# A change to a kernel

A Trainium2 kernel in raw Bass. Each change is traced through the code before it is run; then its result is given, and at the end why.

## The inputs

From the reference program:

~~~python
kernel_name = 'mk_perceiver_d2_seqx_r8_67aae6'
~~~

The reference program's inputs, by name, type and shape:

~~~text
x: float32 [1, 64, 128]
ctx_1024: float32 [1, 6272, 128]
mask_SxS2_ik0: int32 [64, 6272]
L0_xattn_W_q: float32 [128, 1024]
L0_xattn_W_k: float32 [128, 1024]
L0_xattn_W_v: float32 [128, 1024]
L0_xattn_W_o: float32 [1024, 128]
L0_attn_qkv: float32 [384, 128]
L0_attn_wo: float32 [128, 128]
L0_ffn_router_w: float32 [8, 128]
L0_ffn_gate_w: float32 [8, 512, 128]
L0_ffn_up_w: float32 [8, 512, 128]
L0_ffn_down_w: float32 [8, 128, 512]
L1_xattn_Wq: float32 [128, 1024]
L1_xattn_Wk: float32 [128, 1024]
L1_xattn_Wv: float32 [128, 1024]
L1_xattn_Wo: float32 [1024, 128]
L1_xattn_bo: float32 [128]
L1_attn_Wq: float32 [128, 128]
L1_attn_Wk: float32 [128, 128]
L1_attn_Wv: float32 [128, 128]
L1_attn_Wb: float32 [128, 4]
L1_attn_conv_w_q: float32 [128, 4]
L1_attn_conv_w_k: float32 [128, 4]
L1_attn_conv_w_v: float32 [128, 4]
L1_attn_fir_short_w: float32 [4, 32, 5]
L1_attn_fir_long_w: float32 [4, 32, 64]
L1_attn_mlp_w1: float32 [144, 128]
L1_attn_mlp_b1: float32 [128]
L1_attn_mlp_w2: float32 [128, 4]
L1_attn_mlp_b2: float32 [4]
L1_attn_logit_temp: float32 [1]
L1_attn_conv_res_logit: float32 [4]
L1_attn_rms_w: float32 [32]
L1_attn_Wo: float32 [128, 128]
L1_ffn_W_in: float32 [128, 512]
L1_ffn_b_in: float32 [512]
L1_ffn_W_out: float32 [512, 128]
L1_ffn_b_out: float32 [128]
~~~

## The kernel

This version passes the check below. Parts that the changes do not touch are left out, as marked.

~~~python
from contextlib import ExitStack
from functools import partial
import numpy as np
import concourse.bass as bass
from concourse import mybir
P = 128
S = 64
D = 128
H = 16
DK = 64
PAIRS = H // 2
NK = 6272
KT = NK // P
# ... lines 14 to 19 stand in the diff
FF = 512
FT = FF // P
PIECE = EXPERTS * FF // 2
AH, AD = 16, 8
DH, DD = 4, 32
FIR_S, FIR_L, TAPS = 5, 64, 4
LEVELS = 6
BRANCHES = [3, 0, 2, 1]
VALUE_BANKS = ((2, 1), (2, 1), (6, 4))
QK_BANKS = ((0, 1), (4, 5))
GATE_BANKS, DOWN_BANKS = (2, 3, 4, 5), (6, 7, 0, 1)
WARM = [0, 2, 6, 6, 6, 6]
FIR_AT = (18, 22, 27, 32, 37, 42, 47, 50)
FLOOR = 0.08
MASKED = -1e20
MASK_SLOTS = 6
# ... lines 36 to 42 left out
STEPS = CH * RT
BUFS, HALF_BUFS = 4, 5
PV_LAG, ADD_LAG = 5, 6
POOL_FROM = 4
TURN_BANKS, PV_BANKS = (4, 5), (6, 7)
# ... lines 48 to 53 left out
F16 = mybir.dt.float16
# ... lines 55 to 59 left out
for _name, _width in [("ident", P), ("ones", P), ("block32", P), ("later", S), ("upto", S), ("head8", AH),
# ... lines 61 to 72 left out
def constants():
# ... lines 74 to 79 left out
    put("ident", np.eye(P))
# ... lines 81 to 97 left out
def level_masks():
    t = np.zeros((P, LEVELS, S), np.float32)
    u, at = np.arange(P)[:, None] % S, np.arange(S)[None]
    for level in range(LEVELS):
        t[:, level, :] = ((u >> level) + 1 == (at >> level)) * ((at >> level) % 2 == 1)
    return t
def build(nc, dram):
    with ExitStack() as ctx:
        def sb(name, shape, dt=F32):
            return ctx.enter_context(nc.sbuf_tensor(name, shape, dt))
        sems = {}
        def sem(name):
            if name not in sems:
                sems[name] = ctx.enter_context(nc.semaphore(name))
            return sems[name]
        ps = ctx.enter_context(nc.psum_tensor("ps", [P, 8, 512], F32))
# ... lines 114 to 123 stand in the diff
        bound = sb("bound", [P, 2, 5])
        g_scale = sb("g_scale", [P, 2])
        descale = sb("descale", [P, 2])
        ch_scale = sb("ch_scale", [P, 1])
        ch_back = sb("ch_back", [P, 1])
        u_back = sb("u_back", [P, 1])
        shifted = sb("shifted", [P, CH * RT])
        wq = sb("wq", [P, H * DK])
        wkT = sb("wkT", [P, PAIRS, D])
        w_qT = wq[:].rearrange("p (j d) -> p j d", j=PAIRS)
        w_qk = (w_qT, wkT)
        wv = sb("wv", [P, H * DK])
        wo = sb("wo", [P, PAIRS, D])
        a_w = sb("a_w", [P, 4 * D])
        moe = sb("moe", [P, 3 * EXPERTS * FF])
        gateT, upT = moe[:, 0:EXPERTS * FF], moe[:, EXPERTS * FF:2 * EXPERTS * FF]
# ... lines 140 to 149 left out
        ident = C("ident")
        regions = [[moe, EXPERTS * FF, 3 * EXPERTS * FF], [ctxN, 0, KT * D]]
        def late(rows, *shape):
            n = int(np.prod(shape))
            region = next(g for g in regions if g[2] - g[1] >= n)
            v = region[0][0:rows, region[1]:region[1] + n]
            region[1] += n
            return v.rearrange("p (a b) -> p a b", a=shape[0]) if len(shape) > 1 else v
        stats6 = sb("stats6", [P, 6])
        mv = sb("mv", [P, 2])
        veps = sb("veps", [P, 1])
        rstd = sb("rstd", [P, 1])
        xn = sb("xn", [P, D])
        xnT = sb("xnT", [P, P])
        GT_parts = sb("GT_parts", [P, 2, RT * P], F16)
        probs = sb("probs", [P, 4, CK])
        scrap = probs[:, 2:4, :].rearrange("p b k -> p (b k)")
        probsT = sb("probsT", [P, BUFS, CK])
        halves = sb("halves", [P, HALF_BUFS, 2, CK], F16)
# ... lines 169 to 185 stand in the diff
        aqT = probsT[:, 1, 2 * D:3 * D]
        kexp = UT[:].rearrange("p r (a t) -> p (r a) t", a=2)
        sm = probs[:, 0, 0:8 * S].rearrange("p (h t) -> p h t", h=8)
        sm2 = probs[:, 1, 0:8 * S].rearrange("p (h t) -> p h t", h=8)
        smx = sb("smx", [P, 8])
        ssum = sb("ssum", [P, 8])
        PT = probsT[:, 0, 0:4 * P].rearrange("p (j c) -> p j c", j=4)
        rot1 = PT[:, 0:2, :].rearrange("p a b -> p (a b)")
        rot2 = PT[:, 2:4, :].rearrange("p a b -> p (a b)")
        o_s = sb("o_s", [S, D])
        oT = sb("oT", [P, 2, S])
        nlog = sb("nlog", [P, 1])
        eprob = sb("eprob", [P, EXPERTS])
        top8 = sb("top8", [P, 8])
        topi = sb("topi", [P, 8], U32)
# ... lines 201 to 277 left out
        def on_pe(L, n):
            return L == 0 and n % 4 == 3 or n >= STEPS - 3 or n == STEPS - 5
        def on_vector(L, n):
            if L == 0:
                return n in (0, 2) or 4 <= n < 30 and n % 4 == 1 or n == STEPS - 4
            return n % 4 == 3 or n in (0, 1, STEPS - 4)
        def steps_to(L, n):
            return [(l, m) for l in range(L + 1) for m in range(STEPS if l < L else n)]
# ... lines 286 to 291 left out
        def turn_banks(n):
            return {STEPS - 2: (0, 1), STEPS - 1: (2, 3)}.get(n, TURN_BANKS)
# ... lines 294 to 296 left out
            return halves[:, dma_index(L, n) % HALF_BUFS, :, :]
        def turned(L, n, ago=0):
            k = dma_index(L, n) - ago
            return sem(f"turned{k % HALF_BUFS}"), 16 * (k // HALF_BUFS + 1)
        @block.sync
        def _(sp):
            def load(name, dst, src):
                sp.dma_start(dst, dram[src]).then_inc(sem("ld_" + name), 16)
            load("x", x[:], "x")
            load("cst", cst[:], "cst")
            def load_mask(c):
                sp.dma_start(mask_raw(c), dram["mask"][:, c * CK:(c + 1) * CK]).then_inc(sem(f"ld_mask{c}"), 16)
            def load_experts(i):
                part = slice(i * PIECE, (i + 1) * PIECE)
                for name, at in (("gateT", 0), ("upT", 1), ("downT", 2)):
# ... lines 312 to 321 stand in the diff
                sp.wait_ge(*lower_of(L, n))
                if n >= BUFS:
                    sp.wait_ge(sem("pv_done"), L * STEPS + n - BUFS + 1)
                sp.dma_start_transpose(probsT_parts[:, n % BUFS, :, :].rearrange("p h (k r) -> p (h k) r", r=P),
                                       halves_of(L, n).rearrange("p h k -> p (h k)")).then_inc(turned(L, n)[0], 16)
            for c in range(CH):
                keys = slice(c * CK, (c + 1) * CK)
                sp.dma_start(ctxT_raw[:, keys], dram["ctxT"][:, keys]).then_inc(sem(f"ld_ctxT{c}"), 16)
            for c in range(4):
                load_mask(c)
            turn_ctx(0)
            for c in range(4, CH):
                load_mask(c)
            load("par", par[:], "par")
            for n in range(STEPS):
                turn(0, n)
                if n % RT == 3 and n // RT + 1 < CH:
# ... lines 339 to 342 left out
            sp.wait_ge(sem("ctxT_ready"), CH)
            sp.wait_ge(sem("mask_ready"), CH)
            load_experts(0)
            load_experts(1)
            sp.wait_ge(sem("y_ready"), 1)
            load("out1", wv[:], "wv1")
            load("out1", wo[:], "wo1")
            for n in range(STEPS):
# ... lines 351 to 355 left out
            sp.wait_ge(sem("result"), 1)
            sp.dma_start(dram["out"], out_s).then_inc(sem("stored"), 16)
            sp.wait_ge(sem("stored"), 16)
        def flash_pe(pe, L):
            base = L * STEPS
            def score(n):
                c, r, b = n // RT, n % RT, n % 2
                if n >= 2:
                    pe.wait_ge(sem("negmax_ready"), base + n - 1)
# ... lines 365 to 368 left out
                for h, (at, width) in enumerate(((0, 4 * P), (4 * P, CK - 4 * P))):
                    for g_part, c_part in ((0, 0), (0, 1), (1, 0)):
                        keys = 2 * c * CK + c_part * CK + at
                        ins = pe.matmul(ps[:, 2 * b + h, 0:width], GT_parts[:, g_part, r * P:(r + 1) * P],
                                        ctxT_parts[:, keys:keys + width], start=(g_part == 0 and c_part == 0),
                                        stop=(g_part == 1))
                ins.then_inc(sem("scores_ready"), 1)
            def turn(n):
                k = pe_index(L, n)
                pe.wait_ge(sem("exp_done"), base + n + 1)
                if k > 0 and n < STEPS - 2:
                    pe.wait_ge(sem("p_lower"), 2 * k)
                for t in range(TC):
                    ins = pe.transpose(ps[:, turn_banks(n)[t // 4], t % 4 * P:(t % 4 + 1) * P],
                                       probs[:, n % BUFS, t * P:(t + 1) * P], ident)
                    if t == 3:
                        ins.then_inc(sem("p_turned_lo"), 1)
                ins.then_inc(sem("p_turned_hi"), 1)
# ... lines 387 to 393 stand in the diff
                    pe.wait_ge(sem("p_upper"), 2 * pe_index(L, n) + 2)
# ... lines 395 to 405 stand in the diff
            score(1)
            for i in range(STEPS + PV_LAG):
                if i + 2 < STEPS:
                    score(i + 2)
                if 1 <= i < STEPS - 2 and on_pe(L, i - 1):
                    turn(i - 1)
                if i == STEPS + PV_LAG - 1:
                    turn_u_pe(pe, L, range(0, 4))
                if i >= PV_LAG:
                    pv(i - PV_LAG)
                else:
                    stay_warm(pe, 7, 2)
                if i == STEPS - 1:
                    turn(i - 2)
                if STEPS - 1 <= i <= STEPS:
                    turn(i - 1)
        def flash_act(act, L):
            base = L * STEPS
            def exps(n):
                if n >= RT:
                    act.wait_ge(sem("negmax_ready"), base + n + 1)
                    act.activation(alpha[:, n:n + 1], negmax[:, n:n + 1], ACT.Exp,
# ... lines 428 to 434 stand in the diff
                    act.wait_ge(*turned(L, n, HALF_BUFS))
                act.copy(halves_of(L, n)[:, 0, :], probs[:, n % BUFS, :]).then_inc(sem("upper_done"), 1)
            def turned_upper(n):
                k = pe_index(L, n)
                act.wait_ge(sem("p_turned_lo"), k + 1)
                if n >= BUFS:
                    act.wait_ge(sem("pv_done"), base + n - BUFS + 1)
                act.copy(probsT_parts[:, n % BUFS, 0, 0:4 * P], ps[:, turn_banks(n)[0], :]).then_inc(sem("p_upper"), 1)
                act.wait_ge(sem("p_turned_hi"), k + 1)
                act.copy(probsT_parts[:, n % BUFS, 0, 4 * P:CK],
                         ps[:, turn_banks(n)[1], 0:CK - 4 * P]).then_inc(sem("p_upper"), 1)
            for i in range(STEPS + 2):
                if i < STEPS:
                    exps(i)
                if i == 0:
                    upper(0)
                if 2 <= i <= STEPS and not on_pe(L, i - 1):
# ... lines 452 to 458 left out
        def flash_dve(dve, L, aside={}):
            base = L * STEPS
            def maximum(n):
                b = n % 2
                dve.wait_ge(sem("scores_ready"), base + n + 1)
# ... lines 464 to 467 left out
                        dve.wait_ge(sem("p_turned_hi"), pe_index(L, n - BUFS) + 1)
                    else:
                        dve.wait_ge(*lower_of(L, n - BUFS))
                if n >= RT:
                    dve.wait_ge(sem("negmax_ready"), base + n - RT + 1)
                if L == 0:
                    added = maskb[:, n // RT * CK:(n // RT + 1) * CK]
                else:
                    added = zero[:].broadcast_to([P, CK])
                scored = ps[:, 2 * b:2 * b + 2, :].rearrange("p h k -> p (h k)")[:, 0:CK]
                dve.tensor_tensor_reduce(out=probs[:, n % BUFS, :], in0=scored, in1=added,
                                         scale=descale[:, L:L + 1], scalar=negmax[:, n:n + 1], op0=ALU.add,
                                         op1=ALU.min, accum_out=negmax[:, n + RT:n + RT + 1]).then_inc(
                    sem("negmax_ready"), 1)
                dve.wait_ge(sem("negmax_ready"), base + n + 1)
# ... lines 483 to 503 stand in the diff
                    dve.tensor_tensor(probsT_parts[:, n % BUFS, 1, a:a + w], ps[:, turn_banks(n)[part], 0:w],
                                      probsT_parts[:, n % BUFS, 0, a:a + w], ALU.subtract).then_inc(sem("p_lower"), 1)
            for i in range(STEPS + ADD_LAG):
                if i < STEPS:
                    maximum(i)
                if i in aside:
                    aside[i]()
                if 2 <= i < STEPS + 2 and on_vector(L, i - 2) and not on_pe(L, i - 2):
                    lower(dve, L, i - 2)
                if 3 <= i < STEPS + 3 and on_pe(L, i - 3):
                    turned_lower(i - 3)
                if i >= ADD_LAG:
                    add(i - ADD_LAG)
                    if i - ADD_LAG >= (CH - 1) * RT:
                        invert((i - ADD_LAG) % RT)
        def channel_max_dve(dve, chunks):
            for c in chunks:
                dve.wait_ge(sem(f"ld_ctxT{c}"), 16)
                dve.tensor_reduce(ch_amax[:, c:c + 1], ctxT_raw[:, c * CK:(c + 1) * CK], AX, ALU.max,
                                  apply_absolute_value=True).then_inc(sem("ch_max"), 1)
        def channel_scales_dve(dve, seq):
            whole = ch_amax[:, CH + 1:CH + 2]
            dve.wait_ge(sem("ch_max"), CH)
            dve.wait_ge(sem("zeroed"), 1)
            seq(dve.tensor_reduce(whole, ch_amax[:, 0:CH + 1], AX, ALU.max))
# ... lines 529 to 532 left out
            seq(dve.reciprocal(ch_scale[:], whole))
# ... lines 534 to 537 left out
        def ctxT_first_dve(dve, half):
# ... lines 539 to 541 left out
            dve.scalar_tensor_tensor(ctxT_parts[:, CK + half * HALF:CK + (half + 1) * HALF], ctxT_raw[:, keys],
                                     ch_scale[:], ctxT_parts[:, keys], ALU.mult,
                                     ALU.subtract).then_inc(sem("ctxT_ready" if half else "ctxT_lower"), 1)
        def bound_dve(dve, seq, L, total):
            b = bound[:, L, :]
            seq(dve.tensor_copy(b[:, 0:3], total))
# ... lines 548 to 561 left out
        def descale_dve(dve, seq, L, kappa):
            seq(dve.reciprocal(descale[:, L:L + 1], kappa))
# ... lines 564 to 587 left out
        def stay_warm(pe, bank, k):
            for _ in range(k):
                pe.matmul(ps[:, bank, 0:P], ident, ident, start=True, stop=True)
        def norm_pe(pe, i):
# ... lines 592 to 594 left out
            if i < 4:
                pe.transpose(ps[:, 7, 0:P], xn[:], ident).then_inc(sem("ln_turned"), 1)
            else:
                pe.transpose(ps[:, 7, 0:S], xn[0:S, :], C("ident", slice(0, S))[:, 0:S]).then_inc(sem("ln_turned"), 1)
            if i < 5:
                stay_warm(pe, 2, 2)
        def fold_q_pe(pe, i, src):
            if i == 0:
                for j in range(PAIRS):
# ... lines 604 to 608 left out
                for swap in range(2):
                    for k in range(PAIRS // 2):
                        for par_ in range(2):
                            rows, half = slice(par_ * DK, (par_ + 1) * DK), par_ ^ swap
                            j, col = 4 * half + k, k * P + par_ * S
                            ins = pe.matmul(ps[:, 4 + half, col:col + S], wkT[rows, j, :], QT[rows, j, :],
                                            start=True, stop=True)
                            if swap == 0 and k == PAIRS // 2 - 1:
# ... lines 617 to 625 left out
            for half in range(2):
                for k in range(PAIRS // 2):
                    for par_ in range(2):
                        for side in range(2):
                            rows, col = slice(side * S, (side + 1) * S), k * P + par_ * S
                            ins = pe.matmul(ps[rows, 4 + half, col:col + S], w_qk[par_][:, 4 * half + k, rows],
                                            src[:, 0:S], start=True, stop=True)
                ins.then_inc(sem("g_ready"), 1)
        def fold_weights_pe(pe):
            for j in range(PAIRS):
# ... lines 636 to 646 left out
        def fold_q_dve(dve, seq, i):
# ... lines 648 to 661 left out
            if i == 2:
                dve.tensor_scalar(GT[:, 0:4, :].rearrange("p r c -> p (r c)"), ps[:, 4, :], DK ** -0.5, None,
                                  ALU.mult).then_inc(sem("g_copied"), 1)
                return
            seq(dve.tensor_scalar(GT_parts[:, 0, 0:4 * P], ps[:, 4, :], g_scale[:, i:i + 1], None, ALU.mult))
# ... lines 667 to 670 left out
        def g_lower_dve(dve, i, half):
# ... lines 672 to 674 left out
            dve.scalar_tensor_tensor(GT_parts[:, 1, cols], ps[:, 4 + half, :], g_scale[:, i:i + 1],
                                     GT_parts[:, 0, cols], ALU.mult, ALU.subtract).then_inc(sem("g_copied"), 1)
        def channel_sum_act(act, c):
            act.wait_ge(sem(f"ld_ctxT{c}"), 16)
            act.activation(probs[:, c // 4, :], ctxT_raw[:, c * CK:(c + 1) * CK], ACT.Abs,
                           accum_out=ch_amax[:, c:c + 1]).then_inc(sem("ch_max"), 1)
        def fold_q_act(act, i):
            if i == 0:
                loaded(act, "in0")
                act.activation(scrap[:, 0:PAIRS * D], wkT[:].rearrange("p j d -> p (j d)"), ACT.Square,
                               accum_out=squares[:, 0:1])
# ... lines 686 to 690 left out
                act.activation(scrap[:, PAIRS * D:PAIRS * D + PAIRS * S], QT.rearrange("p j s -> p (j s)"), ACT.Square,
                               accum_out=squares[:, 1:2]).then_inc(sem("squares"), 1)
                channel_sum_act(act, 4)
                act.wait_ge(sem("ch_scale"), 1)
                act.activation(ctxT_parts[:, 0:CK], ctxT_raw[:, 0:CK], ACT.Copy,
                               scale=ch_scale[:]).then_inc(sem("ctxT_upper"), 1)
            act.wait_ge(sem("g_ready"), 2 * i + 2)
            if i == 2:
                act.activation(GT[:, 4:8, :].rearrange("p r c -> p (r c)"), ps[:, 5, :], ACT.Copy,
                               scale=DK ** -0.5).then_inc(sem("g_upper"), 1)
                return
            act.wait_ge(sem("g_scale"), i + 1)
            act.activation(GT_parts[:, 0, 4 * P:8 * P], ps[:, 5, :], ACT.Copy,
                           scale=g_scale[:, i:i + 1]).then_inc(sem("g_upper"), 1)
        def project_pe(pe, L, i):
            for j in range(PAIRS):
# ... lines 707 to 719 left out
                if j % (PAIRS // 2) == PAIRS // 2 - 1:
# ... lines 721 to 723 left out
            if i == 1:
                pe.wait_ge(sem("o_copied"), i + 1)
                pe.wait_ge(sem("o_copied_act"), i + 1)
                for k in range(PAIRS // 2):
                    for half in range(2):
                        j = half * PAIRS // 2 + k
                        ins = pe.matmul(ps[half * S:(half + 1) * S, 3, 0:D], OT[:, j, 0, :], wo[:, j, :],
                                        start=(k == 0), stop=(k == PAIRS // 2 - 1))
                ins.then_inc(sem("y_ready"), 1)
                return
            for j in range(PAIRS):
                if j == 0:
                    pe.wait_ge(sem("o_copied"), i + 1)
                if j == PAIRS // 2:
                    pe.wait_ge(sem("o_copied_act"), i + 1)
                if i == 0:
                    ins = pe.matmul(ps[:, 3, 0:D], OT[:, j, :, :].rearrange("p a s -> p (a s)"), wo[:, j, :],
                                    start=(j == 0), stop=(j == PAIRS - 1))
                else:
                    ins = pe.matmul(ps[0:S, 3, 0:D], OT[:, j, 0, :], wo[:, j, :], start=(j == 0),
                                    stop=(j == PAIRS - 1))
            ins.then_inc(sem("y_ready"), 1)
        def output_half(i, half):
            js = slice(half * PAIRS // 2, (half + 1) * PAIRS // 2)
            given = ps[:, VALUE_BANKS[i][half], 0:4 * S].rearrange("p (j s) -> p j s", j=4)
            if i:
                return OT[:, js, 0, :], given
            return OT[:, js, :, :], given.unsqueeze(2).broadcast_to([P, PAIRS // 2, 2, S])
        def project_dve(dve, i):
            dve.wait_ge(sem("o_ready"), 2 * i + 1)
            dve.tensor_copy(*output_half(i, 0)).then_inc(sem("o_copied"), 1)
        def project_act(act, i):
            act.wait_ge(sem("o_ready"), 2 * i + 2)
            act.copy(*output_half(i, 1)).then_inc(sem("o_copied_act"), 1)
        def context_half(half, a):
            js = slice(2 * half, 2 * half + 2)
            return (UT[:].rearrange("p (j a) c -> p j a c", a=2)[:, js, a, :],
                    ps[:, 2 * half + a, 0:2 * P].rearrange("p (j c) -> p j c", j=2))
        def turn_u_pe(pe, L, tiles):
            for r in tiles:
# ... lines 764 to 770 stand in the diff
            dve.wait_ge(sem("ch_back"), 1)
            dve.tensor_scalar(UT[:, RT - 1, :], ps[:, 0, 0:P], u_back[:], None,
                              ALU.mult).then_inc(sem("ut_last"), 1)
# ... lines 774 to 781 stand in the diff
                               scale=u_back[:]).then_inc(sem("ut_copied"), 1)
            for r in range(RT - 2):
                scale(r)
            act.wait_ge(sem("ch_back"), 1)
            copy(0, 0, 4)
            scale(RT - 2)
            scale(RT - 1)
# ... lines 789 to 798 stand in the diff
            fold_q_pe(pe, 0, xnT)
            stay_warm(pe, 6, 12)
            pe.wait_ge(sem("g_copied"), 1)
            flash_pe(pe, 0)
            turn_u_pe(pe, 0, range(4, RT - 1))
            loaded(pe, "out0")
            project_pe(pe, 0, 0)
            loaded(pe, "in1")
            fold_weights_pe(pe)
            norm_pe(pe, 1)
            pe.wait_ge(sem("ln_xnT"), 2)
            loaded(pe, "small_attn")
            pe.wait_ge(sem("w_qk_ready"), 2)
            pe.matmul(ps[:, 0, 0:2 * D], xnT[:], a_w[:, 0:2 * D], start=True, stop=True)
            pe.matmul(ps[:, 1, 0:D], xnT[:], a_w[:, 2 * D:3 * D], start=True, stop=True).then_inc(sem("a_given"), 1)
            stay_warm(pe, 6, 6)
            pe.wait_ge(sem("a_made"), A_MADE["rotated"])
            pe.transpose(ps[:, 2, 0:P], qk[:, 0:D], ident)
            pe.transpose(ps[:, 2, P:2 * P], qk[:, D:2 * D], ident).then_inc(sem("a_given"), 1)
# ... lines 818 to 825 left out
            for j in range(4):
                ins = pe.transpose(ps[:, 4, j * P:(j + 1) * P], sm[:, 2 * j:2 * j + 2, :].rearrange("p a t -> p (a t)"),
                                   ident)
# ... lines 829 to 838 left out
            pe.transpose(ps[:, 6, 0:S], o_s[:], C("ident", slice(0, S))[:, 0:S]).then_inc(sem("a_given"), 1)
# ... lines 840 to 846 left out
            def gate_up(e):
                if e >= 4:
                    pe.wait_ge(sem("m_h"), e - 3)
                for i, w in enumerate((gateT, upT)):
                    for f in range(FT):
                        for side in range(2):
                            at = (e * FT + f) * P + side * S
                            col = (i * FT + f) * S
                            ins = pe.matmul(ps[side * S:(side + 1) * S, GATE_BANKS[e % 4], col:col + S],
                                            w[:, at:at + S], xnT[:, 0:S], start=True, stop=True)
# ... lines 857 to 897 left out
            for half in range(2):
                if half:
                    pe.wait_ge(sem("g_upper"), 3)
                for k in range(RT // 2):
                    for side in range(2):
                        rows = slice(side * S, (side + 1) * S)
                        ins = pe.matmul(ps[rows, 3 - half, k * S:(k + 1) * S], GT[:, half * RT // 2 + k, rows], o1T,
# ... lines 905 to 907 left out
            for f in range(FT):
                ins = pe.transpose(ps[:, 5, f * P:(f + 1) * P], wqi[:, f, :], ident)
            ins.then_inc(sem("f_wturned"), 1)
            stay_warm(pe, 6, 8)
            for half in range(2):
                pe.wait_ge(sem("b_probs"), half + 1)
                for k in range(2):
                    j = 2 * half + k
                    ins = pe.transpose(ps[:, 4 + 3 * half, k * P:(k + 1) * P],
                                       sm[:, 2 * j:2 * j + 2, :].rearrange("p a t -> p (a t)"), ident)
# ... lines 918 to 929 left out
            def conv(i, bank, col):
                for k in range(TAPS):
                    for side in range(2):
                        rows = slice(side * S, (side + 1) * S)
                        ins = pe.matmul(ps[rows, bank, col:col + S], conv_w[:, i, k, rows], xpad[:, k:k + S],
# ... lines 935 to 943 left out
            def by_head(bank, left, right):
                for h in range(DH):
                    dims, side = slice(h * DD, (h + 1) * DD), h // 2
                    ins = pe.matmul(ps[side * S:(side + 1) * S, bank + h % 2, 0:S], left[dims, :], right[dims, :],
# ... lines 948 to 956 left out
            def hop_x(level, right, width):
                for a in range(2):
                    for side in range(2):
                        rows = slice(side * S, (side + 1) * S)
                        ins = pe.matmul(ps[rows, 0, a * width:(a + 1) * width], LT[rows, level, a, :],
                                        right[rows, a, 0:width], start=True, stop=True)
# ... lines 963 to 974 left out
            for side in range(2):
                rows = slice(side * S, (side + 1) * S)
                pe.matmul(ps[rows, 6, 0:S], vpad[rows, FIR_L - 1:], ident[rows, rows], start=True, stop=True)
            for k in range(FIR_S):
                for side in range(2):
                    rows = slice(side * S, (side + 1) * S)
                    at = FIR_L - FIR_S + k
                    ins = pe.matmul(ps[rows, 6, S:2 * S], vpad[rows, at:at + S], fir_short[rows, k, :], start=(k == 0),
# ... lines 983 to 985 left out
            for side in range(2):
                rows = slice(side * S, (side + 1) * S)
                ins = pe.matmul(ps[rows, 5, 0:S], R[rows, :], ident[rows, rows], start=True, stop=True)
# ... lines 989 to 1020 left out
            for a in range(2):
                ins = pe.transpose(ps[0:16, 3, a * P:(a + 1) * P], st[:, a, :, :].rearrange("p b k -> p (b k)"), ident)
# ... lines 1023 to 1037 left out
            for side in range(2):
                rows = slice(side * S, (side + 1) * S)
                ins = pe.matmul(ps[rows, 6, 0:S], om[rows, :], ident[rows, rows], start=True, stop=True)
# ... lines 1041 to 1046 left out
            for i, rows in enumerate((tokens, slice(0, P))):
                n = rows.stop
                pe.wait_ge(sem("f_amx"), i + 1)
                pe.matmul(ps[:, 1 + i, 0:n], amx[rows, :].broadcast_to([n, P]), C("ident", rows)[:, 0:n], start=True,
                          stop=True).then_inc(sem("f_amxb"), 1)
                if i == 0:
                    for side in range(2):
                        half = slice(side * S, (side + 1) * S)
                        pe.matmul(ps[half, 0, 0:S], x[tokens, half], C("ident", tokens)[:, 0:S], start=True, stop=False)
# ... lines 1056 to 1058 left out
                    pe.wait_ge(sem("f_xq"), 1)
                    for f in range(FT):
                        for side in range(2):
                            half = slice(side * S, (side + 1) * S)
                            ins = pe.matmul(ps[half, 3 + f, 0:S], winq[:, f, half], xq, start=True, stop=True)
                        ins.then_inc(sem("f_hidden"), 1)
            pe.wait_ge(sem("f_hq"), 1)
            for f in range(FT):
                for side in range(2):
                    half = slice(side * S, (side + 1) * S)
                    ins = pe.matmul(ps[half, 0, 0:S], wqo[:, f, half], hid[:, f, :], start=False, stop=(f == FT - 1))
            ins.then_inc(sem("f_y"), 1)
        @block.gpsimd
        def _(pool):
            steps = [0]
            def pseq(ins):
# ... lines 1075 to 1083 stand in the diff
            pool.memset(xpad[:, 0:TAPS - 1], 0.0).then_inc(sem("pads"), 1)
            pool.memset(vpad[:, 0:FIR_L - 1], 0.0).then_inc(sem("pads"), 1)
            loaded(pool, "cst")
            norm_pool(pool, 0)
            def mask(c):
                pool.wait_ge(sem(f"ld_mask{c}"), 16)
                pool.tensor_scalar(maskb[:, c * CK:(c + 1) * CK], mask_raw(c), 0.0, MASKED, ALU.is_equal,
                                   ALU.mult).then_inc(sem("mask_ready"), 1)
            def ctxT_upper(c):
                raw = ctxT_raw[:, c * CK:(c + 1) * CK]
                pseq(pool.tensor_tensor(raw, raw, ch_scale[:].broadcast_to([P, CK]), ALU.mult))
                pseq(pool.tensor_copy(ctxT_parts[:, 2 * c * CK:(2 * c + 1) * CK], raw))
            def ctxT_lower(c):
                pool.tensor_tensor(ctxT_parts[:, (2 * c + 1) * CK:(2 * c + 2) * CK], ctxT_raw[:, c * CK:(c + 1) * CK],
                                   ctxT_parts[:, 2 * c * CK:(2 * c + 1) * CK], ALU.subtract).then_inc(
                    sem("ctxT_ready"), 1)
# ... lines 1100 to 1104 left out
            for n in range(STEPS):
# ... lines 1106 to 1109 left out
                c, part = 2 + (n - POOL_FROM) // 6, (n - POOL_FROM) % 6
                if n >= POOL_FROM and c < CH:
                    if part == 0:
                        ctxT_upper(c)
                    if part == 2:
                        ctxT_lower(c)
                    if part == 4:
                        mask(c)
            def quantise_weights(k, stage):
                w, q = ((win, wqi), (wout, wqo))[k]
                up, back = (wsc[:, m, k * FT:(k + 1) * FT].unsqueeze(2).broadcast_to([P, FT, D]) for m in range(2))
                if stage == 0:
                    pool.wait_ge(sem("f_scales"), 1)
                    pseq(pool.tensor_tensor(q, w[:], up, ALU.mult))
                elif stage == 1:
                    pseq(pool.tensor_scalar(q, q, ROUND, ROUND, ALU.add, ALU.subtract))
                elif stage == 2:
                    pseq(pool.tensor_scalar(q, q, -128.0, 127.0, ALU.max, ALU.min))
                else:
# ... lines 1129 to 1138 stand in the diff
                if i == 3:
                    pool.wait_ge(sem("m_down"), EXPERTS // 2)
                    for n in range(STEPS):
                        if not on_pe(1, n) and not on_vector(1, n):
                            lower(pool, 1, n)
                        if 12 <= n < 28 and n % 2 == 0:
                            quantise_weights((n - 12) // 8, (n - 12) // 2 % 4)
                        if n == 30:
                            pool.tensor_copy(LT.rearrange("p l a t -> p (l a) t"),
                                             C("pairs")[:, 0:S].unsqueeze(1).broadcast_to([P, 2 * LEVELS, S])).then_inc(
                                sem("d_lt_ident"), 1)
                    loaded(pool, "delta", "conv")
                    pool.wait_ge(sem("o1T_ready"), 1)
                    pool.tensor_tensor(conv_w, conv_w, d_w[:, 0:3 * D].rearrange("p (i d) -> p i d", i=3).unsqueeze(
                        2).broadcast_to([P, 3, TAPS, D]), ALU.mult).then_inc(sem("d_convw"), 1)
            pool.wait_ge(sem("d_msq"), 1)
# ... lines 1155 to 1157 left out
        def _(act):
# ... lines 1159 to 1166 left out
            act.wait_ge(sem("cleared"), 3)
# ... lines 1168 to 1172 left out
            seq(act.activation(scrap[:, 0:PAIRS * D], wq[:], ACT.Square, accum_out=squares[:, 3:4]))
            act.activation(scrap[:, 0:PAIRS * D], wkT[:].rearrange("p j d -> p (j d)"), ACT.Square,
                           accum_out=squares[:, 4:5]).then_inc(sem("squares"), 1)
            act.wait_ge(sem("a_shifted"), 1)
            act.activation(sm, sm2, ACT.Exp, scale=float(1.0 / np.sqrt(AD))).then_inc(sem("a_exp"), 1)
# ... lines 1178 to 1181 left out
            seq(act.activation(tmpp[:, 1:2], tmpp[:, 0:1], ACT.Exp, scale=-1.0))
# ... lines 1183 to 1190 left out
            act.activation(sres[:, 1, :], W("res"), ACT.Exp, scale=-1.0).then_inc(sem("d_early"), 1)
            loaded(act, "delta")
            act.activation(w1s[:], w1s[:], ACT.Copy, scale=C("w1scale", slice(0, 16))).then_inc(sem("d_early"), 1)
# ... lines 1194 to 1218 left out
            act.activation(tb, ps[:, 1, S:2 * S], ACT.Tanh, scale=0.5).then_inc(sem("d_act"), 1)
# ... lines 1220 to 1244 left out
            act.activation(gsm, gsm, ACT.Exp, scale=rtemp[:]).then_inc(sem("d_gexp"), 1)
# ... lines 1246 to 1251 left out
        def _(dve):
# ... lines 1253 to 1260 left out
            dve.wait_ge(sem("cleared"), 3)
# ... lines 1262 to 1277 left out
            seq(dve.tensor_tensor(vblk[:], ps[:, 1, 0:D].rearrange("p (j a d) -> p j a d", j=PAIRS, a=2),
                                  C("half").unsqueeze(1).unsqueeze(3).broadcast_to([P, PAIRS, 2, AD]), ALU.mult))
# ... lines 1280 to 1292 left out
            def normalise(exp_name, name):
                dve.wait_ge(sem(exp_name), 1)
                seq(dve.tensor_reduce(ssum[:], sm, AX, ALU.add))
                seq(dve.reciprocal(smx[:], ssum[:]))
                dve.tensor_tensor(sm, sm, smx[:].unsqueeze(2).broadcast_to([P, 8, S]),
                                  ALU.mult).then_inc(sem(name), 1)
            shift("a_shifted")
# ... lines 1300 to 1320 left out
            seq(dve.reciprocal(pairsum[:, 1:2], pairsum[:, 0:1]))
# ... lines 1322 to 1338 left out
            seq(dve.reciprocal(coef[:], meanw[:]))
# ... lines 1340 to 1364 left out
                seq(dve.tensor_tensor(x[:], x[:], W("bo"), ALU.add))
            def weight_max(i, w):
                loaded(dve, "ffn")
                seq(dve.tensor_reduce(wamx[:, i * FT:(i + 1) * FT], w[:], AX, ALU.max, apply_absolute_value=True))
            def weight_scales():
                seq(dve.tensor_scalar(wamx[:], wamx[:], 1e-8, None, ALU.max))
                seq(dve.reciprocal(wsc[:, 0, :], wamx[:]))
                seq(dve.tensor_scalar(wsc[:, 0, :], wsc[:, 0, :], 127.0, None, ALU.mult))
                dve.reciprocal(wsc[:, 1, :], wsc[:, 0, :]).then_inc(sem("f_scales"), 1)
            def residual_gate():
                dve.wait_ge(sem("d_early"), D_EARLY["res"])
                seq(dve.tensor_scalar(sres[:, 1, :], sres[:, 1, :], 1.0, None, ALU.add))
                seq(dve.reciprocal(sres[:, 2, :], sres[:, 1, :]))
            def temperature():
                dve.wait_ge(sem("d_ln"), 1)
                seq(dve.scalar_tensor_tensor(tmpp[:, 3:4], W("temp"), 0.0, tmpp[:, 2:3], ALU.max, ALU.add))
                seq(dve.tensor_scalar(tmpp[:, 3:4], tmpp[:, 3:4], 1e-6, None, ALU.add))
                seq(dve.reciprocal(rtemp[:], tmpp[:, 3:4]))
            dve.wait_ge(sem("cleared"), 5)
            dve.wait_ge(sem("zeroed"), 1)
            flash_dve(dve, 1, {0: partial(g_lower_dve, dve, 1, 1), 2: keep_o1, 4: partial(weight_max, 0, win), 6: partial(weight_max, 1, wout),
                               8: weight_scales, 20: residual_gate, 22: temperature})
            project_dve(dve, 1)
            turn_u_dve(dve, 1)
            dve.wait_ge(sem("y_ready"), 2)
            dve.tensor_tensor(o1, o1, ps[:, 3, 0:D], ALU.add).then_inc(sem("o1_ready"), 1)
            dve.wait_ge(sem("o1_turned"), 1)
            dve.tensor_copy(o1T, ps[:, 7, 0:S]).then_inc(sem("o1T_ready"), 1)
            fold_q_dve(dve, seq, 2)
            for half in range(2):
                dve.wait_ge(sem("b_scores"), half + 1)
                dve.tensor_reduce(smx[:, 4 * half:4 * half + 4],
                                  ps[:, 3 - half, 0:4 * S].rearrange("p (h t) -> p h t", h=4), AX, ALU.max,
                                  negate=True).then_inc(sem("b_max"), 1)
            for half in range(2):
                rs = slice(4 * half, 4 * half + 4)
                dve.wait_ge(sem("b_exp"), half + 1)
                seq(dve.tensor_reduce(ssum[:, rs], sm[:, rs, :], AX, ALU.add))
                seq(dve.reciprocal(ssum[:, rs], ssum[:, rs]))
# ... lines 1404 to 1423 left out
            seq(dve.reciprocal(rn[:, 1, :], rn[:, 1, :]))
# ... lines 1425 to 1430 left out
            def pair(level, given):
                mask = levels[:, level, :].bitcast(I32).unsqueeze(1).broadcast_to([P, 2, S])
                dve.copy_predicated(LT[:, level, :, :], mask, given).then_inc(sem("d_lt"), 1)
# ... lines 1434 to 1443 left out
            def center(b):
                for one in range(b.start, b.stop):
                    c, g = (t[:, one, :].rearrange("p (h d) -> p h d", h=2) for t in (cen, br))
                    total = st[:, :, one, 0].unsqueeze(2).broadcast_to([P, 2, DD])
                    ins = dve.scalar_tensor_tensor(c, total, -1.0 / DD, g, ALU.mult, ALU.add)
# ... lines 1449 to 1458 left out
            seq(dve.reciprocal(rn[:, 0, :], rn[:, 0, :]))
# ... lines 1460 to 1476 left out
            for i, (b, name, bank) in enumerate(((delta, "o", 2), (long, "long", 7))):
                dve.wait_ge(sem("d_given"), D_GIVEN[name])
                dve.tensor_copy(br[:, b, :].rearrange("p b c -> p (b c)"), ps[:, bank, 0:S]).then_inc(
# ... lines 1480 to 1501 left out
            seq(dve.reciprocal(gmx[:, 1, :], gmx[:, 0, :]))
# ... lines 1503 to 1523 left out
            def quantise(i, amax_of, src, dst, name):
# ... lines 1525 to 1530 left out
                seq(dve.reciprocal(qs[:, 1:2], qs[:, 0:1]))
# ... lines 1532 to 1540 left out
def kernel(**inputs):
# ... lines 1542 to 1544 left out
    def rows(name, width):
        return np.broadcast_to(a[name].reshape(1, width), (P, width))
# ... lines 1547 to 1598 left out
~~~

## The check

Each version is built for the chip and then run in the instruction-level simulator with its race detector on. The run must end, and the outputs must be finite and agree with the reference within bounds. A version can fail by a data race, a semaphore race, a deadlock, NaN or inf, wrong values, a read of memory that it has not written, or a refusal by the build. The simulator fills memory that was never written with NaN and refuses most reads of bytes that still belong to an earlier tile.

## Change 1, to the kernel above

~~~diff
--- before.py
+++ after.py
@@ -14,6 +14,7 @@
 CH = 7
 TC = KT // CH
 CK = TC * P
+CTX_PAD, CTX_PITCH, UW = 16, 16 + 2 * D, D + 2
 HALF = CK // 2
 RT = H * S // P
 EXPERTS = 8
@@ -114,10 +115,11 @@
         cst = sb("cst", [P, CONST_W])
         par = sb("par", [P, PARAM_W])
         x = sb("x", [P, D])
-        ctxN = sb("ctxN", [P, KT * D])
+        ctxN = sb("ctxN", [P, (KT * CTX_PITCH + CTX_PAD) // 2])
         ctxT_parts = sb("ctxT_parts", [P, 2 * NK], F16)
         maskb = sb("maskb", [P, NK], BF16)
         ctxN_parts = ctxN[:].bitcast(F16)
+        ctxN_tiles = ctxN_parts[:, 0:KT * CTX_PITCH].rearrange("p (t e) -> p t e", e=CTX_PITCH)
         zero = sb("zero", [P, 1], BF16)
         ch_amax = sb("ch_amax", [P, CH + 2])
         squares = sb("squares", [P, 5])
@@ -169,17 +171,17 @@
         probsT_parts = probsT[:].rearrange("p b k -> p (b k)").bitcast(F16).rearrange("p (b h k) -> p b h k", b=4, h=2)
         negmax = sb("negmax", [P, (CH + 1) * RT])
         alpha = sb("alpha", [P, CH * RT])
-        chunksum = sb("chunksum", [P, CH * RT])
-        den = sb("den", [P, RT])
         rden = sb("rden", [P, RT])
-        U = sb("U", [P, RT, D])
-        GT = U
+        U = sb("U", [P, 2 * RT * UW])
+        U_blocks = U[:].rearrange("p (b r e) -> p b r e", b=2, r=RT)
+        GT = U[:, 0:RT * D].rearrange("p (r c) -> p r c", r=RT)
+        den_diag = GT_parts[:].rearrange("p h c -> p (h c)").bitcast(F32).rearrange("p (r c) -> p r c", r=RT)
         UT = sb("UT", [P, RT, P])
         def mask_raw(c):
             if c < MASK_SLOTS:
                 return moe[:, NK + c * CK:NK + (c + 1) * CK].bitcast(I32)
             return UT[:].rearrange("p r c -> p (r c)")[:, 0:CK].bitcast(I32)
-        OT = sb("OT", [P, PAIRS, 2, S])
+        OT = U[:, RT * UW:RT * UW + PAIRS * 2 * S].rearrange("p (j a s) -> p j a s", j=PAIRS, a=2)
         QT = OT[:, 0:4, :, :].rearrange("p j a s -> p (j a) s")
         qk = probsT[:, 1, 0:2 * D]
         vblk = sb("vblk", [P, PAIRS, 2, AD])
@@ -312,10 +314,11 @@
                     sp.dma_start(moe[:, (2 * at + i) * PIECE:(2 * at + i + 1) * PIECE],
                                  dram[name][:, part]).then_inc(sem("ld_experts"), 16)
             def turn_ctx(c):
-                part = slice(2 * c * CK, 2 * (c + 1) * CK)
                 sp.wait_ge(sem("ctxT_ready"), c + 1)
-                sp.dma_start_transpose(ctxN_parts[:, part].rearrange("p (t d) -> p t d", d=P),
-                                       ctxT_parts[:, part]).then_inc(sem(f"ctxN{c % 2}"), 16)
+                for part in range(2):
+                    sp.dma_start_transpose(
+                        ctxN_tiles[:, c * TC:(c + 1) * TC, CTX_PAD + part * D:CTX_PAD + (part + 1) * D],
+                        ctxT_parts[:, (2 * c + part) * CK:(2 * c + part + 1) * CK]).then_inc(sem(f"ctxN{c % 2}"), 16)
             def turn(L, n):
                 if on_pe(L, n):
                     return
@@ -387,7 +390,7 @@
             def pv(n):
                 c, b, bank = n // RT, n % BUFS, PV_BANKS[n % len(PV_BANKS)]
                 if L == 0 and n % RT == 0:
-                    pe.wait_ge(sem(f"ctxN{c % 2}"), 16 * (c // 2 + 1))
+                    pe.wait_ge(sem(f"ctxN{c % 2}"), 32 * (c // 2 + 1))
                 if n >= len(PV_BANKS):
                     pe.wait_ge(sem("u_added"), base + n - len(PV_BANKS) + 1)
                 if on_pe(L, n):
@@ -395,11 +398,11 @@
                     pe.wait_ge(sem("p_lower"), 2 * pe_index(L, n) + 2)
                 else:
                     pe.wait_ge(*turned(L, n))
-                for p_part, c_part in ((0, 0), (0, 1), (1, 0)):
+                for p_part, width in ((0, 2 * UW), (1, UW)):
                     for k in range(TC):
-                        at = 2 * c * CK + c_part * CK + k * D
-                        ins = pe.matmul(ps[:, bank, 0:D], probsT_parts[:, b, p_part, k * P:(k + 1) * P],
-                                        ctxN_parts[:, at:at + D], start=(p_part == 0 and c_part == 0 and k == 0),
+                        at = (c * TC + k) * CTX_PITCH + CTX_PAD - 2
+                        ins = pe.matmul(ps[:, bank, 0:width], probsT_parts[:, b, p_part, k * P:(k + 1) * P],
+                                        ctxN_parts[:, at:at + width], start=(p_part == 0 and k == 0),
                                         stop=(p_part == 1 and k == TC - 1))
                 ins.then_inc(sem("pv_done"), 1)
             score(0)
@@ -428,7 +431,7 @@
                                    bias=negmax[:, n + RT:n + RT + 1], scale=-1.0)
                 act.wait_ge(sem("shifted"), base + n + 1)
                 act.activation(probs[:, n % BUFS, :], probs[:, n % BUFS, :], ACT.Exp, bias=shifted[:, n:n + 1],
-                               scale=-1.0, accum_out=chunksum[:, n:n + 1]).then_inc(sem("exp_done"), 1)
+                               scale=-1.0).then_inc(sem("exp_done"), 1)
             def upper(n):
                 act.wait_ge(sem("exp_done"), base + n + 1)
                 if dma_index(L, n) >= HALF_BUFS:
@@ -483,21 +486,19 @@
                 dve.tensor_scalar(shifted[:, n:n + 1], negmax[:, n + RT:n + RT + 1], PROB_LOG, None,
                                   ALU.add).then_inc(sem("shifted"), 1)
             def add(n):
-                r = n % RT
+                total = U_blocks[:, :, n % RT, :]
+                given = ps[:, PV_BANKS[n % len(PV_BANKS)], 0:2 * UW].rearrange("p (b e) -> p b e", b=2)
+                dve.wait_ge(sem("pv_done"), base + n + 1)
+                if n < RT:
+                    dve.tensor_copy(total, given).then_inc(sem("u_added"), 1)
+                    return
                 dve.wait_ge(sem("exp_done"), base + n + 1)
-                if n >= RT:
-                    dve.wait_ge(sem("den_added"), base + n - RT + 1)
-                dve.tensor_scalar(den[:, r:r + 1], den[:, r:r + 1], alpha[:, n:n + 1], chunksum[:, n:n + 1],
-                                  ALU.mult, ALU.add).then_inc(sem("den_added"), 1)
-                dve.wait_ge(sem("pv_done"), base + n + 1)
-                if n >= RT:
-                    dve.wait_ge(sem("u_added"), base + n - RT + 1)
-                dve.scalar_tensor_tensor(U[:, r, :], U[:, r, :], alpha[:, n:n + 1],
-                                         ps[:, PV_BANKS[n % len(PV_BANKS)], 0:D], ALU.mult, ALU.add).then_inc(
+                dve.wait_ge(sem("u_added"), base + n - RT + 1)
+                dve.scalar_tensor_tensor(total, total, alpha[:, n:n + 1], given, ALU.mult, ALU.add).then_inc(
                     sem("u_added"), 1)
             def invert(r):
-                dve.wait_ge(sem("den_added"), base + (CH - 1) * RT + r + 1)
-                dve.reciprocal(rden[:, r:r + 1], den[:, r:r + 1]).then_inc(sem("den_inverted"), 1)
+                dve.wait_ge(sem("u_added"), base + (CH - 1) * RT + r + 1)
+                dve.reciprocal(rden[:, r:r + 1], U_blocks[:, 0, r, 1:2]).then_inc(sem("den_inverted"), 1)
             def turned_lower(n):
                 for part, (a, w) in enumerate(((0, 4 * P), (4 * P, CK - 4 * P))):
                     dve.wait_ge(sem("p_upper"), 2 * pe_index(L, n) + part + 1)
@@ -764,7 +765,9 @@
                 pe.wait_ge(sem("u_scaled"), L * RT + r + 1)
                 bank = 0 if r == RT - 1 else 4 + r // 4
                 col = 0 if r == RT - 1 else r % 4 * P
-                ins = pe.transpose(ps[:, bank, col:col + P], U[:, r, :], ident)
+                pe.matmul(ps[:, bank, col:col + P], U_blocks[:, 0, r, 2:UW], den_diag[:, r, :], start=True, stop=False)
+                ins = pe.matmul(ps[:, bank, col:col + P], U_blocks[:, 1, r, 0:D], den_diag[:, r, :], start=False,
+                                stop=True)
             ins.then_inc(sem("u_turned"), 1)
         def turn_u_dve(dve, L):
             dve.wait_ge(sem("u_turned"), 3 * L + 3)
@@ -774,8 +777,7 @@
         def turn_u_act(act, L):
             def scale(r):
                 act.wait_ge(sem("den_inverted"), L * RT + r + 1)
-                act.wait_ge(sem("u_added"), L * STEPS + (CH - 1) * RT + r + 1)
-                act.activation(U[:, r, :], U[:, r, :], ACT.Copy, scale=rden[:, r:r + 1]).then_inc(sem("u_scaled"), 1)
+                act.activation(den_diag[:, r, :], ident, ACT.Copy, scale=rden[:, r:r + 1]).then_inc(sem("u_scaled"), 1)
             def copy(half, a, b):
                 act.wait_ge(sem("u_turned"), 3 * L + half + 1)
                 act.activation(UT[:, a:b, :].rearrange("p r c -> p (r c)"), ps[:, 4 + half, 0:(b - a) * P], ACT.Copy,
@@ -789,10 +791,9 @@
             copy(1, 4, RT - 1)
         @block.tensor
         def _(pe):
-            pe.wait_ge(sem("cleared"), 2)
+            pe.wait_ge(sem("cleared"), 1)
             for _ in range(12):
-                pe.matmul(ps[:, 6, :], U[:, 0, :].bitcast(F16)[:, 0:P],
-                          U[:].rearrange("p r d -> p (r d)").bitcast(F16)[:, 0:4 * P], start=True, stop=True)
+                pe.matmul(ps[:, 6, :], U[:].bitcast(F16)[:, 0:P], U[:].bitcast(F16)[:, 0:4 * P], start=True, stop=True)
             loaded(pe, "cst", "in0")
             norm_pe(pe, 0)
             pe.wait_ge(sem("ln_xnT"), 1)
@@ -1075,9 +1076,9 @@
                 steps[0] += 1
                 ins.then_inc(sem("pool_step"), 1)
                 pool.wait_ge(sem("pool_step"), steps[0])
-            pool.memset(alpha[:, 0:RT], 0.0)
-            pool.memset(den[:], 0.0).then_inc(sem("cleared"), 1)
-            pool.memset(U[:], 0.0).then_inc(sem("cleared"), 1)
+            pool.memset(U[:, 0:RT * D], 0.0).then_inc(sem("cleared"), 1)
+            pool.memset(ctxN_tiles[:, :, 0:CTX_PAD], 1.0)
+            pool.memset(ctxN_parts[:, KT * CTX_PITCH:], 1.0).then_inc(sem("cleared"), 1)
             pool.memset(negmax[:, 0:RT], 3e38).then_inc(sem("cleared"), 1)
             pool.memset(ch_amax[:, CH:CH + 1], 1e-20)
             pool.memset(zero[:], 0.0).then_inc(sem("zeroed"), 1)
@@ -1129,10 +1130,7 @@
                     pool.tensor_tensor(q, q, back, ALU.mult).then_inc(sem("f_wq"), 1)
             for i in range(1, 5):
                 if i == 2:
-                    pool.wait_ge(sem("u_turned"), 3)
                     pool.wait_ge(sem("a_shifted"), 1)
-                    pool.memset(den[:], 0.0).then_inc(sem("cleared"), 1)
-                    pool.memset(U[:], 0.0).then_inc(sem("cleared"), 1)
                 if i == 3:
                     bound_pool(pool, 1)
                 norm_pool(pool, i)
~~~

### Trace

1. Hunks in order.
   - Constants: adds `CTX_PAD` = 16, `CTX_PITCH` = 272, `UW` = 130.
   - `ctxN`: grows from 6272 to (49·272+16)/2 = 6672 fp32, and gains the `ctxN_tiles` view.
   - `chunksum` and `den` go. `U` becomes 2·8·130 = 2080 fp32. `GT`, `OT` and `U_blocks` are views of it. `den_diag` is a view of `GT_parts`.
   - `turn_ctx`: two DMA transposes per chunk, each adding 16 to `ctxN{c % 2}`.
   - `pv`: waits for 32 per chunk; matmul widths are 260, then 130.
   - `exps`: loses its accumulator output.
   - `add` and `invert`: a copy for n < 8, no `den_added`, and the reciprocal reads a column of `U_blocks`.
   - `turn_u_pe`: two matmuls against `den_diag` per tile. `scale` writes `den_diag`.
   - Tensor warm-up: waits `cleared` at 1 and reads `U`.
   - Opening memsets: `alpha` and `den` go, `U[:, 0:1024]` and the pads come, still incrementing `cleared`.
   - Pool at i == 2: the `u_turned` wait and two memsets with their `cleared` increments go.

2. Is the context layout sound?
   - Tile t occupies f16 columns 272t to 272t+271: 16 pad columns, 128 upper, 128 lower.
   - A read starts at 272t+14. Width 260 gives two ones, upper, lower, then two ones from the next tile's pad.
   - For t = 48 the end is 13056+14+260 = 13330, inside 13344. Its last two columns come from the memset over 13328 to 13343.
   - The destinations start at bytes 32 and 288 of a 544-byte pitch, all multiples of 32, as the DMA transpose requires.
   - Every byte read has a writer.

3. Is a `ctxN` wait ambiguous with two DMAs per chunk?
   - Chunk 0 waits for 32, chunk 1 for 32 on the other semaphore, chunk 6 for 128.
   - The printed loop's test `n % RT == 3` first holds for a next chunk of 2 at n = 11. By then SP has passed `turn(0, 10)`, which waits `pv_done` at 10−4+1 = 7 (n = 10 is not a PE step).
   - pv(0) itself waited for all 32 of chunk 0, so the next use of that semaphore starts from a settled value. The transposes share one issuing queue, so they are one stream.

4. Does the PV accumulation use its bank properly?
   - 260 fp32 is 1040 bytes, inside one 2 KiB bank.
   - The first matmul has `start` and covers all 260 columns. The p_part 1 matmuls add to columns 0 to 129 only.
   - Block 0 then holds sum, sum, (p upper + p lower)·ctx upper. Block 1 holds p upper·ctx lower, followed by two spare sums.
   - `U_blocks[:, 0, r, 1:2]` therefore is the full denominator. This part is arithmetically right.

5. Does anything read `U` or `alpha` before a write?
   - For n < 8 the new `add` copies all 260 columns, with no use of `alpha`. `exps` writes `alpha` from n = 8, and `add` waits `exp_done` before reading it.
   - The warm-up reads 512 f16 columns, which are 256 fp32, inside the memset of 1024. It waits for the first `cleared` increment, which is that memset's own.

6. Can `den_diag` overwrite `GT_parts` while a score still needs it?
   - `scale(0)` waits `den_inverted`, which follows `u_added` for step 48, hence pv(48).
   - At i = 53 the PE issues score(55) and then pv(48). The Trainium skill's TensorE page has matmuls completing in program order, so the last score read is done.
   - Scaling through a diagonal gives U^T·diag, the scaled transpose.

7. Do `OT` and block 1 of `U` collide?
   - `OT` is columns 1040 to 2063. Half 0 (1040–1551) lies over tiles 0 to 3, half 1 over tiles 3 to 7.
   - Their writers wait `o_ready`, raised by projection matmuls that follow the tile transposes on PE. The tile 7 placement is in left-out lines; no fault shows.

8. Who now raises `cleared`, and who waits on it?
   - Before the change: `den` 1, `U` 2, `negmax` 3 at the start; `den` 4 and `U` 5 at i == 2.
   - After: `U[:, 0:RT * D]` 1, the last pad memset 2, `negmax` 3. The i == 2 increments are removed and nothing in the diff replaces them.
   - Waits: PE at 1; ACT and DVE at 3 (`act.wait_ge(sem("cleared"), 3)`, `dve.wait_ge(sem("cleared"), 3)`). All are met.
   - One more stands unchanged just before the second flash: `dve.wait_ge(sem("cleared"), 5)`. No hunk touches it.

9. Could that wait at 5 be met some other way?
   - The old printed increments come to exactly 5, matching the old constant. A left-out line is not shown to add two more.
   - With 3 as the final value, DVE stops before `flash_dve(dve, 1, ...)`. It never issues `maximum(0)` of layer 1, so `negmax_ready` stays at 56.
   - PE's layer 1 `score(2)` waits `negmax_ready` at 56+1 = 57 and stalls. ACT lacks `shifted` 57, and SP never sees `result`.

10. Other places, briefly.
    - SBUF grows by 1600 + 128 − 256 = 1472 bytes a partition. The full total cannot be formed from the printed lines.
    - The removed `u_turned` wait protected only the removed memsets.

11. Weighing. The layout, denominators and reuse of memory hold up. The stranded wait on `cleared` at 5, against three increments, is certain on every schedule, and no earlier fault shows in layer 0. The forecast is a deadlock at the vector engine's entry to the second flash pass.

Verdict before the run: it deadlocks (chance of passing: 4 in 100).

### Result

The version deadlocked.

~~~text
DeadlockException: Deadlock detected!
simulate(): machine quiescent with 50 timeline(s) still parked — deadlock:
  core 0 I-228: parked on SemWait { wait: SyncWait { sync_type: semaphore, id: 119, ant_name: Some("lower_dve"), wait_mode: sem_ge_imm, wait_value: Some(11), wait_reg: None }, receive_overhead_ns: 0 }
  core 0 I-2320: parked on SemWait { wait: SyncWait { sync_type: semaphore, id: 153, ant_name: Some("negmax_ready"), wait_mode: sem_ge_imm, wait_value: Some(57), wait_reg: None }, receive_overhead_ns: 29 }
~~~

## Trying a fix

Steps 8 and 9 found it: `cleared` ends at 3, so DVE never passes its wait for 5. Hence `negmax_ready` stays below 57 and `lower_dve` below 11, layer 0 having ten DVE steps. With both memsets gone, the repair drops that wait; 3 was already awaited.

~~~diff
--- before.py
+++ after.py
@@ -1379,5 +1379,4 @@
                 seq(dve.tensor_scalar(tmpp[:, 3:4], tmpp[:, 3:4], 1e-6, None, ALU.add))
                 seq(dve.reciprocal(rtemp[:], tmpp[:, 3:4]))
-            dve.wait_ge(sem("cleared"), 5)
             dve.wait_ge(sem("zeroed"), 1)
             flash_dve(dve, 1, {0: partial(g_lower_dve, dve, 1, 1), 2: keep_o1, 4: partial(weight_max, 0, win), 6: partial(weight_max, 1, wout),
~~~

DVE already waits for `cleared` at 3, so it can enter the second flash pass and issue `maximum(0)`. Layer 1 no longer needs a zeroed `U`: `add` copies for n < 8, long after the layer 0 tiles were turned. The risk is an ordering that only the old Pool-to-DVE wait supplied, or a fault in layer 1 reuse of `U`, `OT` and `den_diag` that the deadlock hid. No printed line shows one, so a pass is likely. Chance of passing: 88 in 100.

The patched version passed the check.

The run confirms that the second flash pass starts and ends without that wait, with values in bounds; the patched version was not run on a chip. The patch cures the fault and gives up no part of the change. For tiles 0 to 6 the forecast's "long after the layer 0 tiles were turned" follows from PE's program order, since `add` waits for `pv_done`; for tile 7 it rests on left-out lines, where its call of `turn_u_pe` stands. Pool's wait for `a_shifted` stays.

## Why change 1 failed

The rule is from the code: a `wait_ge` needs enough increments. Before the change the memsets of `den` and `U` at i == 2 supplied the last two, and the wait kept DVE from adding to `U` before it was cleared. `add` now copies for n < 8, so it needs no clearing. A chip would hang too (not run); the Trainium skill's page on debugging hangs names unsatisfiable semaphore waits as a cause.

The trace in hindsight. Steps 8 and 9 decided it, and they hold. Step 10's sum recounts to 1600 + 128 − 256 = 1472 bytes, and step 2's end to 13330 of 13344.

Step 3 rests partly on a left-out loop body, and step 7 left tile 7's placement open. The patched version keeps the layout, the doubled `ctxN` increments and the `OT` overlay, so its pass settles those doubts for the check, though not for the chip.

To carry over. When a change deletes instructions that increment a semaphore, recount all remaining increments and compare them with every wait on that name, including waits on other engines that the diff does not touch.
